# A change to a kernel

A Trainium2 kernel in raw Bass. Each change is traced through the code before it is run; then its result is given, and at the end why.

## The inputs

From the reference program:

~~~python
kernel_name = 'mk_adj_ffn_d1_adj_r2_368e29'
~~~

The reference program's inputs, by name, type and shape:

~~~text
x: float32 [2048, 256]
adj: int32 [2048, 2048]
L0_gnn_W_self: float32 [256, 256]
L0_gnn_b_self: float32 [256]
L0_gnn_W_nb: float32 [256, 256]
L0_gnn_b_nb: float32 [256]
L0_gnn_W_comb: float32 [512, 256]
L0_gnn_b_comb: float32 [256]
L0_ffn_gate_w: float32 [256, 8]
L0_ffn_gate_b: float32 [8]
L0_ffn_w1: float32 [8, 256, 1024]
L0_ffn_b1: float32 [8, 1024]
L0_ffn_w2: float32 [8, 1024, 256]
L0_ffn_b2: float32 [8, 256]
~~~

## The kernel

This version passes the check below. Parts that the changes do not touch are left out, as marked.

~~~python
from contextlib import ExitStack
import concourse.bass as bass
from concourse import mybir
F32 = mybir.dt.float32
F16 = mybir.dt.float16
BF16 = mybir.dt.bfloat16
I32 = mybir.dt.int32
U32 = mybir.dt.uint32
ALU = mybir.AluOpType
ACT = mybir.ActivationFunctionType
AX = mybir.AxisListType.X
RADD = bass.bass_isa.ReduceOp.add
AT = bass.IndirectOffsetOnAxis
P = 128
EPS = 1e-5
TOP_EXP = 15
def wait(eng, sem, value):
    if isinstance(value, int) and value <= 0:
        return
    eng.wait_ge(sem, value)
def gnn_moe_kernel(nc, x, adj, w_self, b_self, w_nb, b_nb, w_comb, b_comb,
                   gate_w, gate_b, w1, b1, w2, b2, out):
    N, D = x.shape
    E, _, I = w1.shape
    KD = D // P
    KI = I // P
    NT = N // P
    HJ = NT // 2
    SLOT_TILES = (2 * N + E * (P - 1)) // P
    BLOCKS = N // P
    ROW = D + 2
    assert NT == 2 * E and BLOCKS * E == P and KD == 2
    hrows = nc.dram_tensor("hrows", [N, ROW], F32, kind="Internal").ap()
    idtab = nc.dram_tensor("idtab", [P, P], I32, kind="Internal").ap()
    idtab_flat = idtab.rearrange("b (s a) -> (b s) a", a=1)
    with ExitStack() as ctx:
        def sb(name, shape, dt):
            return ctx.enter_context(nc.sbuf_tensor(name, shape, dt))
        def psum(name, shape, dt):
            return ctx.enter_context(nc.psum_tensor(name, shape, dt))
        def sem(name):
            return ctx.enter_context(nc.semaphore(name))
# ... lines 43 to 45 left out
        XH = sb("XH", [P, NT, D + 2], F16)
        XL = sb("XL", [P, NT, D], F16)
        adj_rows = sb("adj_rows", [P, 2, N], BF16)
        w_stage = sb("w_stage", [P, 2, KD * I], F32)
        maskT = sb("maskT", [P, 2, NT, P], F16)
        scr1 = W1L[:, E // 2:E].rearrange("p e k i -> p (e k i)").bitcast(F32)
        scr2 = W2S[:, 3 * E // 4:E].rearrange("p e k i -> p (e k i)").bitcast(F32)
        x0 = scr2.rearrange("p (t d) -> p t d", d=D)
# ... lines 54 to 62 left out
        ws_prod = sb("ws_prod", [P, KD, D], F32)
        wn_prod = sb("wn_prod", [P, KD, D], F32)
        bias = sb("bias", [P, D], F32)
        gw = sb("gw", [P, KD, E], F32)
        gb = sb("gb", [P, E], F32)
        bT = sb("bT", [P, NB], F32)
        b1T = bT[:, 0:E * KI].rearrange("p (e c) -> p e c", e=E)
        ident_f = sb("ident_f", [P, P], F32)
        ident_b = sb("ident_b", [P, P], BF16)
        ident_h = sb("ident_h", [P, P], F16)
        before = sb("before", [P, P], BF16)
        ones_b = sb("ones_b", [P, P], BF16)
        iota_e = sb("iota_e", [P, E], F32)
        expert_base = sb("expert_base", [P, E], F32)
        iota_p = sb("iota_p", [P, 1], F32)
        iota_f = sb("iota_f", [P, P], F32)
        slot_ids = sb("slot_ids", [P, NT * 2], I32)
        zero_ids = sb("zero_ids", [P, P], I32)
        minus_half = sb("minus_half", [P, NT], F32)
        ln_stat = sb("ln_stat", [P, NT, 6], F32)
# ... lines 83 to 90 stand in the diff
        h32 = sb("h32", [P, D], F32)
        hT = sb("hT", [P, KD, P], F32)
        hrow = sb("hrow", [P, 2, ROW], F32)
        deg = sb("deg", [P, 2], F32)
        rdeg = sb("rdeg", [P, 2], F32)
# ... lines 96 to 99 left out
        lg = sb("lg", [P, E], F32)
        lmax = sb("lmax", [P, 1], F32)
        lshift = sb("lshift", [P, E], F32)
        pexp = sb("pexp", [P, E], F32)
        psum_e = sb("psum_e", [P, 1], F32)
        prec = sb("prec", [P, 1], F32)
        prob = sb("prob", [P, E], F32)
        top = sb("top", [P, 8], F32)
        top_i = sb("top_i", [P, 8], U32)
        top_f = sb("top_f", [P, 2], F32)
        vdiff = sb("vdiff", [P, 1], F32)
# ... lines 111 to 118 stand in the diff
        dest = sb("dest", [P, 2], F32)
        dest_i = sb("dest_i", [P, 2, 2], I32)
        ssq = sb("ssq", [P, 2], F32)
        fro_now = sb("fro_now", [P, 2], F32)
        fro = sb("fro", [P, 2 * E], F32)
        half_exp = sb("half_exp", [P, 2 * E], I32)
        w_scale = sb("w_scale", [P, 2 * E], I32)
        w_inv = sb("w_inv", [P, 2 * E], I32)
# ... lines 127 to 129 left out
        h_half = sb("h_half", [P, E], I32)
        h_scale = sb("h_scale", [P, E], I32)
        h_inv = sb("h_inv", [P, E], I32)
# ... lines 133 to 156 left out
        ids_now = sb("ids_now", [P, 2, 2], I32)
        src_now = sb("src_now", [P, 2], I32)
        dst_now = sb("dst_now", [P, 2], I32)
        tile_choice = sb("tile_choice", [P, SLOT_TILES], F32)
        tile_expert = sb("tile_expert", [1, SLOT_TILES], I32)
# ... lines 162 to 165 left out
        b2_all = adj_rows[:].rearrange("p u n -> p (u n)").bitcast(F32).rearrange("p (e d) -> p e d", e=E)
        XL_flat = XL[:].rearrange("p t d -> p (t d)")
        mt_flat = maskT[:].rearrange("p u j s -> p (u j s)")
        xg = mt_flat[:, 0:4 * ROW].bitcast(F32).rearrange("p (b d) -> p b d", b=2)
        xgT = mt_flat[:, 2080:3104].rearrange("p (b j s) -> p b j s", b=2, j=4)
        yg = XL_flat[:, 0:1024].bitcast(F32).rearrange("p (b d) -> p b d", b=2)
        y32 = XL_flat[:, 1024:1536].bitcast(F32)
        gate = sb("gate", [P, SLOT_TILES], F32)
# ... lines 174 to 184 stand in the diff
        s_wcomb = sem("s_wcomb")
        s_small = sem("s_small")
        s_const = sem("s_const")
        s_set = sem("s_set")
        s_rstd = sem("s_rstd")
        s_xn = sem("s_xn")
        s_xh = sem("s_xh")
        s_xl = sem("s_xl")
# ... lines 193 to 203 left out
        s_adj = [sem(f"s_adj{u}") for u in range(2)]
        s_w = [sem(f"s_w{u}") for u in range(2)]
        s_x = [sem(f"s_xrow{u}") for u in range(2)]
        s_x1st = [sem(f"s_x1st{u}") for u in range(2)]
        s_hst = [sem(f"s_hst{u}") for u in range(2)]
        s_idst = [sem(f"s_idst{u}") for u in range(2)]
        s_tr = [sem("s_trA"), sem("s_trB")]
        s_mask = [sem("s_maskA"), sem("s_maskB")]
# ... lines 212 to 220 stand in the diff
        s_x1 = sem("s_x1")
        s_ln = sem("s_ln")
        s_ve = sem("s_ve")
        s_rs = sem("s_rs")
        s_h = sem("s_h")
# ... lines 226 to 231 stand in the diff
        s_vdiff = sem("s_vdiff")
        s_ediff = sem("s_ediff")
        s_meta = sem("s_meta")
        s_chosen = sem("s_chosen")
        s_rank = sem("s_rank")
        s_dest = sem("s_dest")
        s_hlo = sem("s_hlo")
        s_hhi = sem("s_hhi")
        s_sq = sem("s_sq")
        s_fro = sem("s_fro")
        s_scl = sem("s_scl")
        s_frc = sem("s_frc")
        s_scale = sem("s_scale")
        s_whi = sem("s_whi")
# ... lines 246 to 258 left out
        s_idn = sem("s_idn")
# ... lines 260 to 279 left out
        def stage_w(u):
            return w_stage[:, u].rearrange("p (k i) -> p k i", k=KD if u == 0 else KI)
        def wsplit(u, e):
            if u == 0:
                hi, lo = W1H[:, e], W1L[:, e]
# ... lines 285 to 298 stand in the diff
        def slot_steps(eng, step, new_round=None, rounds=(SLOT_TILES - 3) // 4, end=SLOT_TILES):
            step(0, 0, 0)
            step(1, 1, 0)
            with eng.Fori(0, rounds) as q:
                if new_round:
                    new_round()
                for j in range(4):
                    step(q * 4 + (2 + j), j % 2, q * 2 + (1 + j // 2))
            if new_round:
                new_round()
            for t in range(2 + 4 * rounds, end):
                step(t, t % 2, t // 2)
# ... lines 311 to 313 left out
        def _(sp):
            for g in range(4):
                sp.dma_start(x0[:, 4 * g:4 * g + 4], x_t[4 * g:4 * g + 4].rearrange("t p d -> p t d")).then_inc(s_xin[g], 16)
# ... lines 317 to 321 left out
            sp.dma_start(bias[:], b_comb.partition_broadcast(P)).then_inc(s_small, 16)
            sp.dma_start(gw[:], gate_w.rearrange("(k p) e -> p k e", p=P)).then_inc(s_small, 16)
            sp.dma_start(gb[:], gate_b.partition_broadcast(P)).then_inc(s_small, 16)
            sp.dma_start(b_rows[0:E * KI, :], b1.rearrange("e (c p) -> (e c) p", p=P)).then_inc(s_small, 16)
            def load_w(i, u, k):
                src = w1_t if u == 0 else w2_t
                e = k
                sp.dma_start(stage_w(u), src[bass.ds(e, 1)].rearrange("a p k i -> p (a k) i")).then_inc(s_w[u], 16)
            load_w(0, 0, 0)
            load_w(1, 1, 0)
            def step(s, u, k):
                if is_step(s, 0, NT - 1):
                    wait(sp, s_h, s - 1)
                    wait(sp, s_x1st[u], 16 * k)
                    sp.dma_start(x1[:, u], x_t[bass.ds(s, 1)].rearrange("t p d -> p (t d)")).then_inc(s_x[u], 16)
                if is_step(s, 1, NT - 2):
                    wait(sp, s_wlo, s)
                    load_w(s + 1, 1 - u, k + u)
# ... lines 340 to 346 stand in the diff
            graph_steps(sp, step)
            sp.wait_ge(s_tr[1], NT)
            sp.dma_start(b2_all, b2.rearrange("e d -> (e d)").partition_broadcast(P).rearrange("p (e d) -> p e d", e=E)).then_inc(s_b2, 16)
        @block.gpsimd
        def _(pool):
            for t in (ident_f, ident_b, ident_h):
                pool.memset(t[:], 0.0).then_inc(s_gps, 1)
            pool.memset(before[:], 1.0).then_inc(s_gps, 1)
# ... lines 355 to 357 left out
            def load_adj(s, u):
                pool.dma_start(adj_rows[:, u], adj_t[bass.ds(s, 1)].rearrange("t p j -> p (t j)")).then_inc(s_adj[u], 16)
            load_adj(0, 0)
            load_adj(1, 1)
            for t in (ident_f, ident_b, ident_h):
# ... lines 363 to 366 left out
            pool.memset(ones_b[:], 1.0).then_inc(s_const, 1)
            pool.memset(XH[:, :, D:D + 2], 1.0).then_inc(s_const, 1)
            pool.memset(chosen_sum[:], 0.0).then_inc(s_const, 1)
            pool.memset(minus_half[:], -0.5).then_inc(s_const, 1)
            pool.iota(iota_e[:], pattern=[[1, E]], base=0, channel_multiplier=0, allow_small_or_imprecise_dtypes=True).then_inc(s_const, 1)
            pool.iota(expert_base[:], pattern=[[N, E]], base=0, channel_multiplier=0, allow_small_or_imprecise_dtypes=True).then_inc(s_const, 1)
            pool.iota(expert_blk[:], pattern=[[BLOCKS, E]], base=0, channel_multiplier=0, allow_small_or_imprecise_dtypes=True).then_inc(s_const, 1)
            pool.iota(iota_p[:], pattern=[[0, 1]], base=0, channel_multiplier=1, allow_small_or_imprecise_dtypes=True).then_inc(s_const, 1)
            pool.iota(iota_f[:], pattern=[[1, P]], base=0, channel_multiplier=0, allow_small_or_imprecise_dtypes=True).then_inc(s_const, 1)
            pool.iota(slot_ids[:].rearrange("p (t c) -> p t c", c=2), pattern=[[2 * P, NT], [1, 2]], base=0, channel_multiplier=2).then_inc(s_const, 1)
            pool.wait_ge(s_const, 14)
            pool.wait_ge(s_set, NT + NT + 1)
            pool.tensor_tensor(ln_rs[:], ln_ve[:], minus_half[:], ALU.pow).then_inc(s_rstd, 1)
            pool.wait_ge(s_b1q, 2)
            pool.partition_all_reduce(b1fro[:], b1q[:], P, RADD).then_inc(s_b1f, 1)
# ... lines 382 to 389 stand in the diff
                    pool.nop(nofuse=True)
                    halves = hrow[:, u, 0:D].bitcast(F16)
                    pool.tensor_copy(halves[:, 0:D], h32[:]).then_inc(s_hhi, 1)
# ... lines 393 to 408 stand in the diff
                    pool.partition_all_reduce(fro_now[:, u:u + 1], ssq[:, u:u + 1], P, RADD).then_inc(s_fro, 1)
                if is_step(s, 1, NT):
# ... lines 411 to 425 stand in the diff
            pool.wait_ge(s_blk, 1)
            pool.indirect_dma_start(out=ids[0:SLOT_TILES, :], out_offset=None, in_=idtab,
                                    in_offset=AT(ap=blk_i[0:SLOT_TILES, 0:1], axis=0)).then_inc(s_ids, 16)
            for u in range(2):
                pool.wait_ge(s_hst[u], 16 * (NT // 2))
                pool.wait_ge(s_x1st[u], 16 * (NT // 2))
            pool.wait_ge(s_table, 1)
            def gather(t, u):
                pool.tensor_copy(src_now[:, u:u + 1], tile_src[:, bass.ds(t, 1)]).then_inc(s_src, 1)
                wait(pool, s_src, t + 1)
                pool.nop(nofuse=True)
                pool.indirect_dma_start(out=xg[:, u], out_offset=None, in_=hrows,
                                        in_offset=AT(ap=src_now[:, u:u + 1], axis=0)).then_inc(s_xg[u], 16)
            def gather_next(t, u):
                wait(pool, s_wsel, t - 1)
                pool.nop(nofuse=True)
# ... lines 442 to 447 left out
            def scatter(t, u):
                pool.tensor_copy(dst_now[:, u:u + 1], tile_dst[:, bass.ds(t, 1)]).then_inc(s_dst, 1)
# ... lines 450 to 455 left out
                pool.indirect_dma_start(out=out, out_offset=AT(ap=dst_now[:, u:u + 1], axis=0),
                                        in_=yg[:, u], in_offset=None, bounds_check=N - 1, oob_is_err=False,
                                        compute_op=ALU.add).then_inc(s_add, 16)
            def step(t, u, k):
                if is_step(t, 0, SLOT_TILES - 4):
                    gather_next(t + 3, 1 - u)
                if is_step(t, 1, SLOT_TILES):
                    scatter(t - 1, 1 - u)
            slot_steps(pool, step, rounds=(SLOT_TILES - 7) // 4, end=SLOT_TILES + 1)
            pool.wait_ge(s_add, 16 * SLOT_TILES)
        @block.scalar
        def _(act):
            act.wait_ge(s_const, 6)
            for i, (src, dst) in enumerate(((bank[2], selfT), (bank[3], nbT))):
                act.wait_ge(s_setT, i + 1)
                act.activation(dst, src[:].rearrange("p (k d) -> p k d", k=KD), ACT.Copy).then_inc(s_setTc, 1)
            for i, (src, dst) in enumerate(((bank[4], ws_prod), (bank[5], wn_prod))):
                act.wait_ge(s_setP, i + 1)
                act.activation(dst[:], src[:].rearrange("p (k d) -> p k d", k=KD), ACT.Copy).then_inc(s_setPc, 1)
            for g in range(4):
                act.wait_ge(s_xn, g + 1)
# ... lines 477 to 506 stand in the diff
            act.wait_ge(s_table, 1)
            def step(t, u, k):
                e = act.value_load(tile_expert[0:1, bass.ds(t, 1)], min_val=0, max_val=E - 1)
                for half in range(2):
                    wait(act, s_mm1[half], t + 1)
                    wait(act, s_hidl[half], t)
                    for c in range(4 * half, 4 * half + 4):
                        src = bank[1 + 2 * u + half][:, (c % 4) * P:(c % 4 + 1) * P]
                        ins = act.activation(act32[:, c], src, ACT.Relu, scale=scaleA[:, bass.ds(e, 1)],
                                             bias=biasA[:, bass.ds(e, 1), c:c + 1].rearrange("p a c -> p (a c)"))
                    ins.then_inc(s_act[half], 1)
            slot_steps(act, step)
        @block.vector
        def _(dve):
            n = 0
            for g in range(4):
                dve.wait_ge(s_xin[g], 16)
                for t in range(4 * g, 4 * g + 4):
                    dve.bn_stats(ln_stat[:, t], x0[:, t]).then_inc(s_set, 1)
                    n += 1
            dve.wait_ge(s_set, n)
            for t in range(NT):
                dve.bn_aggr(ln_mv[:, t], ln_stat[:, t]).then_inc(s_set, 1)
                n += 1
            dve.wait_ge(s_set, n)
            dve.tensor_scalar(ln_ve[:], ln_mv[:, :, 1], EPS, None, ALU.add).then_inc(s_set, 1)
            n += 1
            dve.wait_ge(s_b1T, 1)
            dve.tensor_copy(bT[:], bank[7][:, 0:NB]).then_inc(s_b1q, 1)
            dve.wait_ge(s_b1q, 1)
            dve.wait_ge(s_const, 6)
# ... lines 538 to 554 stand in the diff
            n += 1
# ... lines 556 to 588 stand in the diff
                    dve.scalar_tensor_tensor(out=lo, in0=stage_w(o),
# ... lines 590 to 636 stand in the diff
                                             op0=ALU.max, op1=ALU.add).then_inc(s_x1, 1)
                    wait(dve, s_x1, c + 1)
                    dve.bn_stats(st2[:], x1[:, o]).then_inc(s_ln, 1)
                    wait(dve, s_ln, base + 1)
                    dve.nop(nofuse=True)
# ... lines 642 to 659 stand in the diff
            def link(ins):
                nonlocal n
                ins.then_inc(s_tab, 1)
                n += 1
                dve.wait_ge(s_tab, n)
            link(dve.tensor_copy(cnt[:], cnt_ps))
            link(dve.tensor_scalar(cnt_i[:], cnt[:], float(P - 1), None, ALU.add))
            link(dve.tensor_scalar(tiles_i[:], cnt_i[:], 7, None, ALU.logical_shift_right))
            link(dve.tensor_copy(ntile[:], tiles_i[:]))
            src = ntile[:]
            for i, d in enumerate((1, 2, 4)):
                link(dve.tensor_copy(pfx[:, i, 0:d], src[:, 0:d]))
                link(dve.tensor_tensor(pfx[:, i, d:E], src[:, d:E], src[:, 0:E - d], ALU.add))
                src = pfx[:, i]
            link(dve.tensor_tensor(start_t[:], src, ntile[:], ALU.subtract))
            link(dve.tensor_scalar(past[:], src, iota_p[:], None, ALU.is_le))
# ... lines 676 to 684 left out
            def plink(ins):
                nonlocal m
                ins.then_inc(s_prm, 1)
# ... lines 688 to 741 left out
            def step(t, u, k):
                for half in range(2):
                    part = slice(4 * half, 4 * half + 4)
                    wait(dve, s_act[half], t + 1)
                    wait(dve, s_mm2, t - 1)
                    dve.tensor_copy(hid_h[:, u, part], act32[:, part]).then_inc(s_hidh[half], 1)
                    wait(dve, s_hidh[half], t + 1)
                    dve.tensor_tensor(hid_l[:, u, part], act32[:, part], hid_h[:, u, part], ALU.subtract).then_inc(s_hidl[half], 1)
                    if half == 0 and is_step(t, 0, SLOT_TILES - 2):
                        rows_turned(t + 1, 1 - u)
                if not isinstance(t, int) or t >= 1:
                    rows_out(t - 1, 1 - u)
# ... lines 754 to 756 left out
        def _(pe):
            pe.wait_ge(s_const, 14)
            pe.wait_ge(s_small, 96)
            pe.transpose(bank[7][:, 0:NB], b_rows, ident_f[0:NB, 0:NB]).then_inc(s_b1T, 1)
            pe.wait_ge(s_wself, 32)
            for src, dst in ((raw_self, bank[2]), (raw_nb, bank[3])):
                for kb in range(KD):
                    for ka in range(KD):
                        at = kb * D + ka * P
                        ins = pe.transpose(dst[:, at:at + P], src[:, ka, kb * P:(kb + 1) * P], ident_f[:])
                ins.then_inc(s_setT, 1)
            pe.wait_ge(s_wcomb, 16)
            for i, (src, dst) in enumerate(((selfT, bank[4]), (nbT, bank[5]))):
                pe.wait_ge(s_setTc, i + 1)
                for ka in range(KD):
                    for kb in range(KD):
                        ins = pe.matmul(dst[:, ka * D:(ka + 1) * D], src[:, kb, ka * P:(ka + 1) * P], raw_comb[:, i * KD + kb],
                                        start=(kb == 0), stop=(kb == KD - 1))
                ins.then_inc(s_setP, 1)
            pe.wait_ge(s_bcols, 2 * KD)
            for i in range(2 * KD):
                ins = pe.matmul(bank[6][:, 0:D], bias_cols[:, i], raw_comb[:, i], start=(i == 0), stop=(i == 2 * KD - 1))
            ins.then_inc(s_setP, 1)
# ... lines 780 to 839 stand in the diff
            pe.wait_ge(s_tokf, 1)
            R = SLOT_TILES
            for i in range(3):
                pe.transpose(bank[4][:, 64 * i:64 * i + R], tok_f[0:R, i], ident_f[0:R, 0:R])
            pe.transpose(bank[4][0:1, 192:192 + R], tcol[0:R, 2:3], ident_f[0:R, 0:R]).then_inc(s_tabT, 1)
            def turn_rows(t, u, k):
                wait(pe, s_xg[u], 16 * (k + 1))
                wait(pe, s_xgc, t)
                for j in range(4):
                    ins = pe.transpose(bank[0][:, 64 * j:64 * (j + 1)].bitcast(F16), xg[:, u, j * 64:(j + 1) * 64].bitcast(F16), ident_h[:])
                ins.then_inc(s_xgT, 1)
            def expert_of(t):
                return pe.value_load(tile_expert[0:1, bass.ds(t, 1)], min_val=0, max_val=E - 1)
            def up(e, t, u, c):
# ... lines 854 to 857 left out
                dst = bank[1 + 2 * u + c // 4][:, (c % 4) * P:(c % 4 + 1) * P]
                for kd in range(KD):
                    cols = slice(c * P, (c + 1) * P)
# ... lines 861 to 865 left out
                if c % 4 == 3:
                    ins.then_inc(s_mm1[c // 4], 1)
# ... lines 868 to 885 left out
            def step(t, u, k):
                nonlocal e_last
                e_now = expert_of(t)
                if e_last is None and is_step(t, 1, SLOT_TILES):
                    e_last = expert_of(t - 1)
                for c in range(KI):
                    up(e_now, t, u, c)
                    if is_step(t, 1, SLOT_TILES):
                        down(e_last, t - 1, 1 - u, c)
                    if c == 3 and is_step(t, 0, SLOT_TILES - 2):
                        turn_rows(t + 1, 1 - u, k + u)
                e_last = e_now
# ... lines 898 to 921 left out
~~~

## The check

Each version is built for the chip and then run in the instruction-level simulator with its race detector on. The run must end, and the outputs must be finite and agree with the reference within bounds. A version can fail by a data race, a semaphore race, a deadlock, NaN or inf, wrong values, a read of memory that it has not written, or a refusal by the build. The simulator fills memory that was never written with NaN and refuses most reads of bytes that still belong to an earlier tile. The race detector takes semaphore waits and drains, with what follows from them, as order. Queue order serves between TensorE's matmuls and transposes, except in the row-tile case below; on another engine it does not order a compute instruction's write after an earlier compute instruction's read, whatever the distance. It also counts as data races, when nothing orders them, two engines on one PSUM bank and 32-partition quadrant, reads included; two matmuls from different row tiles of one tiling mode into one bank and quadrant; and two Pool instructions in which different Q7 cores both read or both write the same 16 partitions, the cores being counted from each operand's start partition. A wait on an engine's compute instruction covers its earlier compute instructions. Most reads of SBUF or PSUM bytes last written under another tensor's name are refused, padding included.

## Change 1, to the kernel above

~~~diff
--- before.py
+++ after.py
@@ -83,8 +83,7 @@
         ln_mv = sb("ln_mv", [P, NT, 2], F32)
         ln_ve = sb("ln_ve", [P, NT], F32)
         ln_rs = sb("ln_rs", [P, NT], F32)
-        x32 = sb("x32", [P, D], F32)
-        aggn = sb("aggn", [P, D], F32)
+        mean_nb = sb("mean_nb", [P, D], F32)
         cT = sb("cT", [P, 4, P], F32)
         pre = sb("pre", [P, D], F32)
         x1 = sb("x1", [P, 2, D], F32)
@@ -111,8 +110,8 @@
         ediff = sb("ediff", [P, 1], F32)
         eplus = sb("eplus", [P, 1], F32)
         gate0 = sb("gate0", [P, 1], F32)
-        pick = sb("pick", [P, 2, E], F32)
-        chosen = sb("chosen", [P, E], BF16)
+        pick = sb("pick", [P, 2, 2, E], F32)
+        chosen = sb("chosen", [P, 2, E], BF16)
         chosen_sum = sb("chosen_sum", [P, E], BF16)
         place = sb("place", [P, E], F32)
         pjunk = sb("pjunk", [P, 2, E], F32)
@@ -174,11 +173,11 @@
         bank = [psum(f"bank{i}", [P, 512], F32) for i in range(8)]
         mask_ps = [bank[i][:].bitcast(BF16).rearrange("p (j s) -> p j s", s=P) for i in range(2)]
         agg_ps = [bank[2], bank[3]]
-        trx_ps = bank[4][:].rearrange("p (k s) -> p k s", s=P)
-        pre_ps = bank[5][:, 0:D]
+        deg_ps = bank[4][:, 0:2]
+        pre_ps = bank[5]
         hT_ps = bank[6][:, 0:D].rearrange("p (k s) -> p k s", s=P)
         lg_ps = bank[7][:, 0:E]
-        rank_ps = bank[7][:, 16:16 + E]
+        rank_ps = bank[4][:, 16:16 + E]
         cnt_ps = bank[7][:, 32:32 + E]
         s_xin = [sem(f"s_xin{g}") for g in range(4)]
         s_wself = sem("s_wself")
@@ -212,9 +211,7 @@
         s_agg = sem("s_agg")
         s_deg = sem("s_deg")
         s_rdeg = sem("s_rdeg")
-        s_aggn = sem("s_aggn")
-        s_x32 = sem("s_x32")
-        s_ct = sem("s_ct")
+        s_nb = sem("s_nb")
         s_ctc = sem("s_ctc")
         s_pre = sem("s_pre")
         s_prec = sem("s_prec")
@@ -226,6 +223,8 @@
         s_ht = sem("s_ht")
         s_htc = sem("s_htc")
         s_lg = sem("s_lg")
+        s_lgc = sem("s_lgc")
+        s_slot = sem("s_slot")
         s_gate = sem("s_gate")
         s_shift = sem("s_shift")
         s_pexp = sem("s_pexp")
@@ -285,14 +284,15 @@
             else:
                 hi, lo = W2S[:, e, :, 0:D], W2S[:, e, :, D:2 * D]
             return hi.rearrange("p a k i -> p (a k) i"), lo.rearrange("p a k i -> p (a k) i")
-        LAST = NT + 1
+        ROUTE_LAST = NT + 1
+        LAST = NT + 2
         def graph_steps(eng, step):
             for s in range(4):
                 step(s, s % 2, s // 2)
-            with eng.Fori(0, NT // 2 - 3) as q:
+            with eng.Fori(0, NT // 2 - 4) as q:
                 for u in range(2):
                     step(q * 2 + (4 + u), u, q + 2)
-            for s in range(NT - 2, NT + 2):
+            for s in range(NT - 4, LAST + 1):
                 step(s, s % 2, s // 2)
         def is_step(s, lo, hi):
             return not isinstance(s, int) or lo <= s <= hi
@@ -340,7 +340,7 @@
                 if is_step(s, 1, NT):
                     wait(sp, s_x1, s)
                     sp.dma_start(out_t[bass.ds(s - 1, 1)].rearrange("t p d -> p (t d)"), x1[:, 1 - u]).then_inc(s_x1st[1 - u], 16)
-                if is_step(s, 2, LAST):
+                if is_step(s, 2, ROUTE_LAST):
                     wait(sp, s_hlo, s - 1)
                     wait(sp, s_meta, s - 1)
                     sp.dma_start(hrows_t[bass.ds(s - 2, 1)].rearrange("t p d -> p (t d)"), hrow[:, u]).then_inc(s_hst[u], 16)
@@ -382,8 +382,19 @@
             pool.wait_ge(s_xl, 4)
             pool.wait_ge(s_xh, 4)
             pool.wait_ge(s_idz, 16)
+            pool.wait_ge(s_tr[1], 1)
+            load_adj(2, 0)
             def step(s, u, k):
-                if is_step(s, 2, LAST):
+                if is_step(s, 3, LAST):
+                    wait(pool, s_dest, s - 2)
+                    pool.nop(nofuse=True)
+                    pool.tensor_copy(ids_now[:, 1 - u], slot_ids[:, bass.ds((s - 3) * 2, 2)]).then_inc(s_idn, 1)
+                    wait(pool, s_idn, s - 2)
+                    pool.nop(nofuse=True)
+                    for c in range(2):
+                        pool.indirect_dma_start(out=idtab_flat, out_offset=AT(ap=dest_i[:, 1 - u, c:c + 1], axis=0),
+                                                in_=ids_now[:, 1 - u, c:c + 1], in_offset=None).then_inc(s_idst[1 - u], 16)
+                if is_step(s, 2, ROUTE_LAST):
                     wait(pool, s_hst[u], 16 * (k - 1))
                     pool.nop(nofuse=True)
                     wait(pool, s_h, s - 1)
@@ -393,16 +404,10 @@
                     wait(pool, s_hhi, s - 1)
                     pool.nop(nofuse=True)
                     pool.tensor_tensor(halves[:, D:2 * D], h32[:], halves[:, 0:D], ALU.subtract).then_inc(s_hlo, 1)
-                if is_step(s, 0, NT - 1):
-                    wait(pool, s_ct, s)
+                if is_step(s, 0, NT - 4):
+                    wait(pool, s_tr[1], s + 2)
                     pool.nop(nofuse=True)
-                    src_h = XH[:, bass.ds(s, 1), 0:D].rearrange("p a d -> p (a d)")
-                    src_l = XL[:, bass.ds(s, 1), :].rearrange("p a d -> p (a d)")
-                    pool.tensor_tensor(x32[:], src_h, src_l, ALU.add).then_inc(s_x32, 1)
-                if is_step(s, 0, NT - 3):
-                    wait(pool, s_tr[1], s + 1)
-                    pool.nop(nofuse=True)
-                    load_adj(s + 2, u)
+                    load_adj(s + 3, 1 - u)
                 if is_step(s, 0, NT - 1):
                     wait(pool, s_sq, s + 1)
                     pool.nop(nofuse=True)
@@ -411,15 +416,6 @@
                     wait(pool, s_ve, s)
                     pool.nop(nofuse=True)
                     pool.tensor_tensor(rs2[:, 1 - u:2 - u], ve2[:, 1 - u:2 - u], minus_half[:, 0:1], ALU.pow).then_inc(s_rs, 1)
-                if is_step(s, 2, LAST):
-                    wait(pool, s_dest, s - 1)
-                    pool.nop(nofuse=True)
-                    pool.tensor_copy(ids_now[:, u], slot_ids[:, bass.ds((s - 2) * 2, 2)]).then_inc(s_idn, 1)
-                    wait(pool, s_idn, s - 1)
-                    pool.nop(nofuse=True)
-                    for c in range(2):
-                        pool.indirect_dma_start(out=idtab_flat, out_offset=AT(ap=dest_i[:, u, c:c + 1], axis=0),
-                                                in_=ids_now[:, u, c:c + 1], in_offset=None).then_inc(s_idst[u], 16)
             graph_steps(pool, step)
             for u in range(2):
                 pool.wait_ge(s_idst[u], 32 * (NT // 2))
@@ -477,30 +473,32 @@
                 act.activation(XH[:, 4 * g:4 * g + 4, 0:D], x0[:, 4 * g:4 * g + 4], ACT.Copy).then_inc(s_xh, 1)
             def step(s, u, k):
                 if is_step(s, 1, NT):
-                    wait(act, s_rdeg, s)
-                    wait(act, s_ct, s - 1)
-                    act.activation(aggn[:], agg_ps[1 - u][:, 0:D], ACT.Copy, scale=rdeg[:, 1 - u:2 - u]).then_inc(s_aggn, 1)
-                    wait(act, s_ct, s)
+                    wait(act, s_agg, s)
                     wait(act, s_pre, s - 1)
-                    act.activation(cT[:], trx_ps, ACT.Copy).then_inc(s_ctc, 1)
-                if is_step(s, 2, LAST):
+                    act.activation(cT[:], agg_ps[1 - u][:].rearrange("p (k s) -> p k s", s=P), ACT.Copy).then_inc(s_ctc, 1)
+                    hi, _ = wsplit(1 - u, bass.ds(k if u else k - 1, 1))
+                    wait(act, s_scale, s)
+                    act.activation(hi, stage_w(1 - u), ACT.Copy,
+                                   scale=w_scale[:, bass.ds(s - 1, 1)].bitcast(F32)).then_inc(s_whi, 1)
+                if is_step(s, 0, NT - 1):
+                    junk, _ = wsplit(u, bass.ds(k, 1))
+                    wait(act, s_w[u], 16 * (k + 1))
+                    wait(act, s_frc, s - 1)
+                    act.activation(junk, stage_w(u), ACT.Square, accum_out=ssq[:, u:u + 1]).then_inc(s_sq, 1)
+                if is_step(s, 2, ROUTE_LAST):
                     wait(act, s_ht, s - 1)
                     wait(act, s_lg, s - 2)
                     act.activation(hT[:], hT_ps, ACT.Copy).then_inc(s_htc, 1)
-                if is_step(s, 0, NT - 1):
-                    hi, _ = wsplit(u, bass.ds(k, 1))
-                    wait(act, s_w[u], 16 * (k + 1))
-                    wait(act, s_fro, s - 1)
-                    act.activation(hi, stage_w(u), ACT.Square, accum_out=ssq[:, u:u + 1]).then_inc(s_sq, 1)
-                if is_step(s, 2, LAST):
+                if is_step(s, 1, NT):
+                    wait(act, s_pre, s)
+                    wait(act, s_rdeg, s)
+                    wait(act, s_prec, s - 1)
+                    act.activation(mean_nb[:], pre_ps[:, 0:D], ACT.Copy, scale=rdeg[:, 1 - u:2 - u]).then_inc(s_nb, 1)
+                if is_step(s, 2, ROUTE_LAST):
                     wait(act, s_shift, s - 1)
                     act.activation(pexp[:], lshift[:], ACT.Exp, accum_out=psum_e[:]).then_inc(s_pexp, 1)
                     wait(act, s_vdiff, s - 1)
                     act.activation(ediff[:], vdiff[:], ACT.Exp).then_inc(s_ediff, 1)
-                if is_step(s, 0, NT - 1):
-                    wait(act, s_scale, s + 1)
-                    act.activation(hi, stage_w(u), ACT.Copy,
-                                   scale=w_scale[:, bass.ds(s, 1)].bitcast(F32)).then_inc(s_whi, 1)
             graph_steps(act, step)
             act.wait_ge(s_param, 1)
             act.wait_ge(s_wlo, NT)
@@ -538,17 +536,20 @@
             for i in range(2 * KD):
                 dve.tensor_scalar(bias_cols[:, i], ones_b[:], bT[:, E * KI + i:E * KI + i + 1], None, ALU.mult).then_inc(s_bcols, 1)
             dve.wait_ge(s_rstd, 1)
-            for g in range(4):
-                for t in range(4 * g, 4 * g + 4):
-                    ins = dve.tensor_scalar(x0[:, t], x0[:, t], ln_mv[:, t, 0:1], ln_rs[:, t:t + 1], ALU.subtract, ALU.mult)
-                    if t % 4 < 3:
-                        ins.then_inc(s_set, 1)
-                        n += 1
-                ins.then_inc(s_xn, 1)
-                dve.wait_ge(s_set, n)
-                dve.wait_ge(s_xn, g + 1)
-                dve.wait_ge(s_xh, g + 1)
-                dve.tensor_tensor(XL[:, 4 * g:4 * g + 4], x0[:, 4 * g:4 * g + 4], XH[:, 4 * g:4 * g + 4, 0:D], ALU.subtract).then_inc(s_xl, 1)
+            for g in range(5):
+                if g < 4:
+                    for t in range(4 * g, 4 * g + 4):
+                        ins = dve.tensor_scalar(x0[:, t], x0[:, t], ln_mv[:, t, 0:1], ln_rs[:, t:t + 1], ALU.subtract, ALU.mult)
+                        if t % 4 < 3:
+                            ins.then_inc(s_set, 1)
+                            n += 1
+                    ins.then_inc(s_xn, 1)
+                if g >= 1:
+                    part = slice(4 * g - 4, 4 * g)
+                    dve.wait_ge(s_set, n)
+                    dve.wait_ge(s_xn, g)
+                    dve.wait_ge(s_xh, g)
+                    dve.tensor_tensor(XL[:, part], x0[:, part], XH[:, part, 0:D], ALU.subtract).then_inc(s_xl, 1)
             dve.wait_ge(s_setP, 3)
             dve.tensor_tensor(bias[:], bank[6][:, 0:D], bias[:], ALU.add).then_inc(s_bias, 1)
             dve.tensor_tensor(b1sq, bT[:, 0:E * KI], bT[:, 0:E * KI], ALU.mult).then_inc(s_set, 1)
@@ -556,33 +557,51 @@
             dve.wait_ge(s_set, n)
             dve.tensor_reduce(b1q[:], b1sq.rearrange("p (e c) -> p e c", e=E), AX, ALU.add).then_inc(s_b1q, 1)
             dve.wait_ge(s_bias, 1)
-            GATE = 15
+            GATE = 11
+            SLOT = 3
             LN = 2
+            def mask(s, u):
+                for half in range(2):
+                    wait(dve, s_tr[half], s + 1)
+                    wait(dve, s_agg, s - 1)
+                    dve.tensor_scalar(maskT[:, u, HJ * half:HJ * (half + 1)], mask_ps[half], 0.0, None,
+                                      ALU.is_gt).then_inc(s_mask[half], 1)
+            mask(0, 0)
             def step(s, u, k):
                 o = 1 - u
                 if is_step(s, 1, NT):
-                    wait(dve, s_agg, s)
-                    dve.tensor_scalar(deg[:, o:o + 1], agg_ps[o][:, D:D + 1], 1.0, None, ALU.max).then_inc(s_deg, 1)
-                    wait(dve, s_deg, s)
-                    dve.reciprocal(rdeg[:, o:o + 1], deg[:, o:o + 1]).then_inc(s_rdeg, 1)
-                if is_step(s, 2, LAST):
+                    col = bass.ds(s - 1, 1)
+                    wait(dve, s_fro, s)
+                    dve.tensor_scalar(half_exp[:, col], fro_now[:, o:o + 1].bitcast(I32), 24, None, ALU.logical_shift_right).then_inc(s_scl, 1)
+                    wait(dve, s_scl, s)
+                    dve.tensor_scalar(w_scale[:, col], half_exp[:, col], -float(2 ** 23), float((189 + TOP_EXP) * 2 ** 23),
+                                      ALU.mult, ALU.add).then_inc(s_scale, 1)
+                    dve.tensor_copy(fro[:, col], fro_now[:, o:o + 1]).then_inc(s_frc, 1)
+                if is_step(s, 2, ROUTE_LAST):
                     wait(dve, s_rs, s - 1)
                     wait(dve, s_ht, s - 2)
                     wait(dve, s_hlo, s - 2)
                     dve.tensor_scalar(h32[:], x1[:, u], mv2[:, u, 0:1], rs2[:, u:u + 1], ALU.subtract, ALU.mult).then_inc(s_h, 1)
-                if is_step(s, 0, NT - 1):
-                    for half in range(2):
-                        wait(dve, s_tr[half], s + 1)
-                        wait(dve, s_agg, s - 1)
-                        dve.tensor_scalar(maskT[:, u, HJ * half:HJ * (half + 1)], mask_ps[half], 0.0, None,
-                                          ALU.is_gt).then_inc(s_mask[half], 1)
-                    col = bass.ds(s, 1)
-                    wait(dve, s_fro, s + 1)
-                    dve.tensor_copy(fro[:, col], fro_now[:, u:u + 1]).then_inc(s_frc, 1)
-                    dve.tensor_scalar(half_exp[:, col], fro_now[:, u:u + 1].bitcast(I32), 24, None, ALU.logical_shift_right).then_inc(s_scl, 1)
-                    wait(dve, s_scl, s + 1)
-                    dve.tensor_scalar(w_scale[:, col], half_exp[:, col], -float(2 ** 23), float((189 + TOP_EXP) * 2 ** 23),
-                                      ALU.mult, ALU.add).then_inc(s_scale, 1)
+                if is_step(s, 1, NT):
+                    wait(dve, s_agg, s)
+                    wait(dve, s_nb, s - 2)
+                    dve.tensor_scalar(deg[:, o:o + 1], deg_ps[:, o:o + 1], 1.0, None, ALU.max).then_inc(s_deg, 1)
+                    wait(dve, s_deg, s)
+                    dve.reciprocal(rdeg[:, o:o + 1], deg[:, o:o + 1]).then_inc(s_rdeg, 1)
+                if is_step(s, 3, LAST):
+                    r, base = s - 3, (s - 3) * SLOT
+                    wait(dve, s_rank, r + 1)
+                    dve.tensor_tensor(place[:], rank_ps, expert_base[:], ALU.add).then_inc(s_slot, 1)
+                    dve.tensor_tensor(chosen_sum[:], chosen_sum[:], chosen[:, o], ALU.add).then_inc(s_slot, 1)
+                    wait(dve, s_slot, base + 1)
+                    for c in range(2):
+                        ins = dve.tensor_tensor_reduce(pjunk[:, c], place[:], pick[:, o, c], 1.0, 0.0, ALU.mult, ALU.add, dest[:, c:c + 1])
+                    ins.then_inc(s_slot, 1)
+                    wait(dve, s_slot, base + 3)
+                    wait(dve, s_idst[o], 32 * (k - 2 + u))
+                    dve.tensor_copy(dest_i[:, o], dest[:]).then_inc(s_dest, 1)
+                if is_step(s, 0, NT - 2):
+                    mask(s + 1, o)
                 if is_step(s, 1, NT):
                     hi, lo = wsplit(o, bass.ds(k if u else k - 1, 1))
                     wait(dve, s_whi, s)
@@ -590,47 +609,9 @@
                                              scalar=w_scale[:, bass.ds(s - 1, 1)].bitcast(F32),
                                              in1=hi,
                                              op0=ALU.mult, op1=ALU.subtract).then_inc(s_wlo, 1)
-                if is_step(s, 2, LAST):
-                    r = s - 2
-                    base, i = r * GATE, 0
-                    wait(dve, s_lg, r + 1)
-                    dve.tensor_tensor(lg[:], lg_ps, gb[:], ALU.add).then_inc(s_gate, 1)
-                    wait(dve, s_gate, base + 1)
-                    dve.tensor_reduce(lmax[:], lg[:], AX, ALU.max).then_inc(s_gate, 1)
-                    wait(dve, s_gate, base + 2)
-                    dve.tensor_scalar(lshift[:], lg[:], lmax[:], None, ALU.subtract).then_inc(s_shift, 1)
-                    wait(dve, s_pexp, r + 1)
-                    dve.reciprocal(prec[:], psum_e[:]).then_inc(s_gate, 1)
-                    wait(dve, s_gate, base + 3)
-                    dve.tensor_scalar(prob[:], pexp[:], prec[:], None, ALU.mult).then_inc(s_gate, 1)
-                    wait(dve, s_gate, base + 4)
-                    dve.nop(nofuse=True)
-                    dve.max(top[:], prob[:]).then_inc(s_gate, 1)
-                    wait(dve, s_gate, base + 5)
-                    dve.tensor_tensor(vdiff[:], top[:, 1:2], top[:, 0:1], ALU.subtract).then_inc(s_vdiff, 1)
-                    dve.max_index(top_i[:], top[:], prob[:]).then_inc(s_gate, 1)
-                    wait(dve, s_gate, base + 6)
-                    dve.tensor_copy(top_f[:], top_i[:, 0:2]).then_inc(s_gate, 1)
-                    wait(dve, s_gate, base + 7)
-                    for c in range(2):
-                        dve.tensor_scalar(pick[:, c], iota_e[:], top_f[:, c:c + 1], None, ALU.is_equal).then_inc(s_gate, 1)
-                    wait(dve, s_gate, base + 9)
-                    wait(dve, s_rank, r)
-                    dve.tensor_tensor(chosen[:], pick[:, 0], pick[:, 1], ALU.add).then_inc(s_chosen, 1)
-                    wait(dve, s_ediff, r + 1)
-                    dve.tensor_scalar(eplus[:], ediff[:], 1.0, None, ALU.add).then_inc(s_gate, 1)
-                    wait(dve, s_gate, base + 10)
-                    dve.reciprocal(gate0[:], eplus[:]).then_inc(s_gate, 1)
-                    wait(dve, s_gate, base + 11)
-                    wait(dve, s_hst[u], 16 * (k - 1))
-                    meta = hrow[:, u, D:ROW]
-                    dve.tensor_copy(meta[:, 0:1], gate0[:]).then_inc(s_gate, 1)
-                    dve.scalar_tensor_tensor(out=meta[:, 1:2], in0=ediff[:], scalar=-1.0, in1=gate0[:],
-                                             op0=ALU.add, op1=ALU.mult).then_inc(s_meta, 1)
-                if is_step(s, 1, NT):
                     c, base = s - 1, (s - 1) * LN
-                    wait(dve, s_pre, c + 1)
-                    dve.tensor_tensor(pre[:], pre_ps, bias[:], ALU.add).then_inc(s_prec, 1)
+                    wait(dve, s_nb, c + 1)
+                    dve.tensor_tensor(pre[:], mean_nb[:], pre_ps[:, D:2 * D], ALU.add).then_inc(s_prec, 1)
                     wait(dve, s_prec, c + 1)
                     wait(dve, s_x[o], 16 * (k + u))
                     dve.scalar_tensor_tensor(out=x1[:, o], in0=pre[:], scalar=0.0, in1=x1[:, o],
@@ -642,18 +623,43 @@
                     dve.bn_aggr(mv2[:, o], st2[:]).then_inc(s_ln, 1)
                     wait(dve, s_ln, base + 2)
                     dve.tensor_scalar(ve2[:, o:o + 1], mv2[:, o, 1:2], EPS, None, ALU.add).then_inc(s_ve, 1)
-                if is_step(s, 2, LAST):
-                    r, base = s - 2, (s - 2) * GATE
-                    wait(dve, s_rank, r + 1)
-                    dve.tensor_tensor(place[:], rank_ps, expert_base[:], ALU.add).then_inc(s_gate, 1)
-                    dve.tensor_tensor(chosen_sum[:], chosen_sum[:], chosen[:], ALU.add).then_inc(s_gate, 1)
-                    wait(dve, s_gate, base + 13)
+                if is_step(s, 2, ROUTE_LAST):
+                    r = s - 2
+                    base = r * GATE
+                    wait(dve, s_lg, r + 1)
+                    dve.tensor_tensor(lg[:], lg_ps, gb[:], ALU.add).then_inc(s_lgc, 1)
+                    wait(dve, s_lgc, r + 1)
+                    dve.tensor_reduce(lmax[:], lg[:], AX, ALU.max).then_inc(s_gate, 1)
+                    wait(dve, s_gate, base + 1)
+                    dve.tensor_scalar(lshift[:], lg[:], lmax[:], None, ALU.subtract).then_inc(s_shift, 1)
+                    wait(dve, s_pexp, r + 1)
+                    dve.reciprocal(prec[:], psum_e[:]).then_inc(s_gate, 1)
+                    wait(dve, s_gate, base + 2)
+                    dve.tensor_scalar(prob[:], pexp[:], prec[:], None, ALU.mult).then_inc(s_gate, 1)
+                    wait(dve, s_gate, base + 3)
+                    dve.nop(nofuse=True)
+                    dve.max(top[:], prob[:]).then_inc(s_gate, 1)
+                    wait(dve, s_gate, base + 4)
+                    dve.tensor_tensor(vdiff[:], top[:, 1:2], top[:, 0:1], ALU.subtract).then_inc(s_vdiff, 1)
+                    dve.max_index(top_i[:], top[:], prob[:]).then_inc(s_gate, 1)
+                    wait(dve, s_gate, base + 5)
+                    dve.tensor_copy(top_f[:], top_i[:, 0:2]).then_inc(s_gate, 1)
+                    wait(dve, s_gate, base + 6)
                     for c in range(2):
-                        ins = dve.tensor_tensor_reduce(pjunk[:, c], place[:], pick[:, c], 1.0, 0.0, ALU.mult, ALU.add, dest[:, c:c + 1])
-                    ins.then_inc(s_gate, 1)
-                    wait(dve, s_gate, base + 15)
-                    wait(dve, s_idst[u], 32 * (k - 1))
-                    dve.tensor_copy(dest_i[:, u], dest[:]).then_inc(s_dest, 1)
+                        dve.tensor_scalar(pick[:, u, c], iota_e[:], top_f[:, c:c + 1], None, ALU.is_equal).then_inc(s_gate, 1)
+                    wait(dve, s_gate, base + 8)
+                    wait(dve, s_rank, r - 1)
+                    dve.tensor_tensor(chosen[:, u], pick[:, u, 0], pick[:, u, 1], ALU.add).then_inc(s_chosen, 1)
+                    wait(dve, s_ediff, r + 1)
+                    dve.tensor_scalar(eplus[:], ediff[:], 1.0, None, ALU.add).then_inc(s_gate, 1)
+                    wait(dve, s_gate, base + 9)
+                    dve.reciprocal(gate0[:], eplus[:]).then_inc(s_gate, 1)
+                    wait(dve, s_gate, base + 10)
+                    wait(dve, s_hst[u], 16 * (k - 1))
+                    meta = hrow[:, u, D:ROW]
+                    dve.tensor_copy(meta[:, 0:1], gate0[:]).then_inc(s_gate, 1)
+                    dve.scalar_tensor_tensor(out=meta[:, 1:2], in0=ediff[:], scalar=-1.0, in1=gate0[:],
+                                             op0=ALU.add, op1=ALU.mult).then_inc(s_meta, 1)
             graph_steps(dve, step)
             dve.wait_ge(s_cnt, 1)
             n = 0
@@ -780,60 +786,66 @@
             pe.wait_ge(s_setPc, 2)
             pe.wait_ge(s_bias, 1)
             pe.wait_ge(s_b1q, 1)
+            def transpose_rows(s, u, k):
+                wait(pe, s_adj[u], 16 * (k + 1))
+                for half in range(2):
+                    wait(pe, s_mask[half], s)
+                    for j in range(HJ):
+                        at = (half * HJ + j) * P
+                        ins = pe.transpose(mask_ps[half][:, j], adj_rows[:, u, at:at + P], ident_b[:])
+                    ins.then_inc(s_tr[half], 1)
             def aggregate(s, u, half):
                 for j in range(HJ * half, HJ * (half + 1)):
                     if isinstance(s, int) and s == 0 and j % 4 == 0:
                         pe.wait_ge(s_xl, j // 4 + 1)
-                    pe.matmul(agg_ps[u][:, 0:D + 1], maskT[:, u, j], XH[:, j, 0:D + 1], start=(j == 0), stop=False)
-                    ins = pe.matmul(agg_ps[u][:, 0:D], maskT[:, u, j], XL[:, j], start=False, stop=(j == NT - 1))
-                return ins
+                    for kd in range(KD):
+                        cols = slice(kd * P, (kd + 1) * P)
+                        pe.matmul(agg_ps[u][:, cols], XH[:, j, cols], maskT[:, u, j], start=(j == 0 and kd == 0), stop=False)
+                        pe.matmul(agg_ps[u][:, cols], XL[:, j, cols], maskT[:, u, j], start=False, stop=(j == NT - 1 and kd == KD - 1))
+                    pe.matmul(deg_ps[:, u:u + 1], maskT[:, u, j], XH[:, j, D:D + 1], start=(j == 0), stop=(j == NT - 1))
+            transpose_rows(0, 0, 0)
             def step(s, u, k):
+                if is_step(s, 3, LAST):
+                    wait(pe, s_chosen, s - 2)
+                    wait(pe, s_dest, s - 3)
+                    pe.matmul(rank_ps, before[:], chosen[:, 1 - u], start=True, stop=False)
+                    pe.matmul(rank_ps, ones_b[:], chosen_sum[:], start=False, stop=True).then_inc(s_rank, 1)
                 if is_step(s, 0, NT - 1):
-                    wait(pe, s_adj[u], 16 * (k + 1))
-                    for half in range(2):
-                        wait(pe, s_mask[half], s)
-                        for j in range(HJ):
-                            at = (half * HJ + j) * P
-                            ins = pe.transpose(mask_ps[half][:, j], adj_rows[:, u, at:at + P], ident_b[:])
-                        ins.then_inc(s_tr[half], 1)
-                if is_step(s, 1, NT):
-                    wait(pe, s_aggn, s)
-                    wait(pe, s_x32, s)
+                    wait(pe, s_mask[0], s + 1)
                     wait(pe, s_ctc, s - 1)
-                    for i, src in enumerate((aggn, x32)):
-                        for kd in range(KD):
-                            ins = pe.transpose(trx_ps[:, i * KD + kd], src[:, kd * P:(kd + 1) * P], ident_f[:])
-                    ins.then_inc(s_ct, 1)
-                if is_step(s, 2, LAST):
+                    wait(pe, s_rdeg, s - 1)
+                    aggregate(s, u, 0)
+                if is_step(s, 0, NT - 2):
+                    transpose_rows(s + 1, 1 - u, k + u)
+                if is_step(s, 0, NT - 1):
+                    wait(pe, s_mask[1], s + 1)
+                    aggregate(s, u, 1)
+                    for kd in range(KD):
+                        cols = slice(kd * P, (kd + 1) * P)
+                        dst = agg_ps[u][:, D + kd * P:D + (kd + 1) * P]
+                        pe.matmul(dst, XH[:, bass.ds(s, 1), cols].rearrange("p a d -> p (a d)"), ident_h[:], start=True, stop=False)
+                        ins = pe.matmul(dst, XL[:, bass.ds(s, 1), cols].rearrange("p a d -> p (a d)"), ident_h[:], start=False, stop=True)
+                    ins.then_inc(s_agg, 1)
+                if is_step(s, 2, ROUTE_LAST):
                     wait(pe, s_h, s - 1)
                     wait(pe, s_htc, s - 2)
                     for kd in range(KD):
                         ins = pe.transpose(hT_ps[:, kd], h32[:, kd * P:(kd + 1) * P], ident_f[:])
                     ins.then_inc(s_ht, 1)
-                if is_step(s, 0, NT - 1):
-                    wait(pe, s_mask[0], s + 1)
-                    wait(pe, s_aggn, s - 1)
-                    aggregate(s, u, 0)
-                if is_step(s, 2, LAST):
+                if is_step(s, 1, NT):
+                    wait(pe, s_ctc, s)
+                    wait(pe, s_prec, s - 1)
+                    for kd in range(KD):
+                        pe.matmul(pre_ps[:, 0:D], cT[:, kd], wn_prod[:, kd], start=(kd == 0), stop=(kd == KD - 1))
+                    for kd in range(KD):
+                        pe.matmul(pre_ps[:, D:2 * D], cT[:, KD + kd], ws_prod[:, kd], start=(kd == 0), stop=False)
+                    pe.matmul(pre_ps[:, D:2 * D], ident_f[:], bias[:], start=False, stop=True).then_inc(s_pre, 1)
+                if is_step(s, 2, ROUTE_LAST):
                     wait(pe, s_htc, s - 1)
-                    wait(pe, s_dest, s - 2)
+                    wait(pe, s_lgc, s - 2)
                     for kd in range(KD):
                         ins = pe.matmul(lg_ps, hT[:, kd], gw[:, kd], start=(kd == 0), stop=(kd == KD - 1))
                     ins.then_inc(s_lg, 1)
-                if is_step(s, 1, NT):
-                    wait(pe, s_ctc, s)
-                    wait(pe, s_prec, s - 1)
-                    for i in range(2 * KD):
-                        prod = wn_prod if i < KD else ws_prod
-                        ins = pe.matmul(pre_ps, cT[:, i], prod[:, i % KD], start=(i == 0), stop=(i == 2 * KD - 1))
-                    ins.then_inc(s_pre, 1)
-                if is_step(s, 2, LAST):
-                    wait(pe, s_chosen, s - 1)
-                    pe.matmul(rank_ps, before[:], chosen[:], start=True, stop=False)
-                    pe.matmul(rank_ps, ones_b[:], chosen_sum[:], start=False, stop=True).then_inc(s_rank, 1)
-                if is_step(s, 0, NT - 1):
-                    wait(pe, s_mask[1], s + 1)
-                    aggregate(s, u, 1).then_inc(s_agg, 1)
             graph_steps(pe, step)
             pe.wait_ge(s_dest, NT)
             pe.matmul(cnt_ps, ones_b[:], chosen_sum[:], start=True, stop=True).then_inc(s_cnt, 1)
~~~

### Trace

1. Hunks in order.
   - `x32` and `aggn` go and `mean_nb` is added. `pick` and `chosen` become two-slot.
   - PSUM: `deg_ps = bank[4][:, 0:2]`, `rank_ps = bank[4][:, 16:16 + E]`, and `pre_ps` is all of bank 5.
   - Semaphores: `s_aggn`, `s_x32` and `s_ct` go; `s_nb`, `s_lgc` and `s_slot` come.
   - `graph_steps`: LAST is NT + 2, and the Fori has NT//2 - 4 rounds.
   - SP stores move to ROUTE_LAST.
   - Pool: adjacency tile 2 is preloaded, the id scatter moves to steps 3..LAST, and the x32 add goes.
   - ACT: `cT` comes straight from `agg_ps`, the weight scaling moves one step later, and `mean_nb` is new.
   - DVE: XL is staggered, `mask` runs one step ahead, and scale, degree, slot and gate blocks are reordered.
   - PE: transposed aggregation, degree matmuls in bank 4, self rows into the agg bank, rank at the head of the step.

2. Loop bounds. With KD == 2, D = 256. The XL/XH code over 4 groups of 4 gives NT = 16, so E = 8. Steps 0..3 are printed, the Fori has 4 rounds giving steps 4..11, then steps 12..18 follow. All of 0..18 are covered once. In the Fori, q*2+(4+u) has k = q+2, which is s//2. A step number held in a register makes every `is_step` true, and steps 4..11 lie inside every range used, the narrowest being 0..NT-4 = 12. This closes.

3. Adjacency. Tiles 0 and 1 load early. `load_adj(2, 0)` waits for `s_tr[1]` >= 1, after the transposes of tile 0. In step s, `wait(pool, s_tr[1], s + 2)` covers tile s+1 before tile s+3 goes into slot 1-u. At s = 12 tile 15 is loaded. PE waits for 16*(k+1): tile 1 gives k = 0, and tile 2 from step 1 gives k+u = 1, so 32. The counts agree.

4. Can the queues lock? PE step s needs mask s+1, made by DVE step s-1; `s_chosen` s-2, made by DVE step s-1; and `s_ctc` s-1, made by ACT step s-1. DVE step s needs `s_rank` s-2, which heads PE step s, then `s_tr` s+2, from PE step s after `aggregate(s, u, 0)`. ACT step s needs `s_scale` s, which DVE writes early in step s from Pool step s-1. Pool step s waits first for `s_dest` s-2, which DVE step s produces from `s_rs` s-1 (Pool step s-1) and `s_rank`. `s_nb` s then comes from ACT after `s_pre` s on PE. No cycle appears.

5. Accumulation bits in the agg bank. The first matmul has start at j == 0, kd == 0. It clears the whole 2 KiB bank, and kd = 1 then overwrites where bits are clear and accumulates after. The self-row groups start at columns 256 and 384 once the first group is over; the Trainium skill's page on PSUM says a start clears bits and not data, so the aggregated columns survive. Bank 5 likewise closes its first group before the second starts. In bank 4 the rank group closes before the degree group opens, and the degree group spans both halves with no other start in bank 4. Values hold.

6. New operands: `deg_ps` matmuls use F16 `maskT` and F16 `XH[:, j, D:D + 1]`, memset to 1.0 under `s_const` 14. The bias matmul is F32 by F32, behind `s_bias`. `mean_nb` is written by ACT under `s_nb` before DVE reads it, and `wait(act, s_prec, s - 1)` protects its reuse. All are legal and written.

7. Slot counts. Per route, `place`, `chosen_sum` and the last reduce increment `s_slot`: 3, equal to SLOT. GATE: lmax 1, prec 2, prob 3, max 4, max_index 5, top_f 6, picks 7 and 8, eplus 9, gate0 10, meta 11. This equals 11.

8. Bank 5 users: PE writes after `s_prec` s-1; ACT reads after `s_pre` s; DVE reads `pre_ps[:, D:2 * D]` after `s_nb` s. Every pair is ordered.

9. Bank 7: the logits matmul waits for `s_lgc` s-2, which the DVE read of `lg_ps` increments. The old wait on `s_dest` is not needed there because rank has left the bank.

10. Bank 4: is each DVE read kept apart from PE writes? The DVE degree read in step s is `dve.tensor_scalar(deg[:, o:o + 1], deg_ps[:, o:o + 1], ...)`, after `wait(dve, s_agg, s)`. On PE, step s begins right after that same increment, and `aggregate(s, u, 0)` waits for `s_mask[0]` s+1, `s_ctc` s-1 and `s_rdeg` s-1. Trip s = 1: PE finishes step 0 and `s_agg` is 1. DVE may read column 0 of bank 4. PE needs `s_mask[0]` >= 2, given by `mask(1, 1)` in DVE step 0, ahead of the degree read; `s_ctc` >= 0 and `s_rdeg` >= 0 are skipped. PE then writes `deg_ps[:, 1:2]`, the same bank and all four quadrants. `s_mask[1]` >= 2 in the second half also comes from step 0. Nothing orders that write against the DVE read.

11. Middle trip s = 6: DVE reads column 1 after `s_agg` 6. PE step 6 waits for `s_rdeg` 5, the previous tile's reciprocal, so column 0 may be written meanwhile. The wait protects reuse of the same column, not the bank. The same holds for `place`: DVE reads `rank_ps` after `s_rank` 4, while PE goes from that rank matmul straight to degree matmuls in bank 4. The rank matmul's own waits, `s_chosen` 4 and `s_dest` 3, are met in DVE step 5, so it too can meet the degree read of step 6. The skill's PSUM page states that a different address in the same bank and quadrant still collides, and asks for guarding by bank and quadrant.

12. Forecast: counts, addresses and values hold and no deadlock shows. The fault met first should be the unordered pair on bank 4 at step 1, the DVE degree read against PE's degree matmuls, present on every schedule as a missing edge. The rank read from step 3 on repeats it.

Verdict before the run: it fails with a data race (chance of passing: 5 in 100).

### Result

The version failed with a data race.

~~~text
PsumBankConflict: PSUM bank conflict (core 0): DVE READ(bank4) and the earlier PE WRITE(bank4) both use PSUM bank 4, partitions 0-31, and nothing orders them: the earlier instruction is PE instruction #157 and engine DVE is only synchronized with PE instructions through #137.
Prior Instruction I-3243 :  PE Matmult out=[dt.float32@bank4_set+1:[[512, 128], [1, 1]]] in=[dt.float16@XH_set+1030:[[4128, 128], [1, 1]], dt.float16@maskT_set+2432:[[4096, 128], [1, 128]]] start_tensor_calc=False stop_tensor_calc=False tile_size=(128, 128) tile_position=(0, 0) 
Current Instruction I-1765 : DVE TensorScalarPtr wait:S[s_agg]>=1 out=[dt.float32@deg_set:[[2, 128], [1, 1]]] in=[dt.float32@bank4_set:[[512, 128], [1, 1]], 1] op0=AluOpType.max reverse0=False op1=AluOpType.bypass reverse1=False apply_transpose=False is_tensor_scalar_addr=False is_scalar_tensor_tensor=False is_tensor_tensor_scan=False negate_second_output=False  update:S[s_deg]++1
~~~

## Trying a fix

Trace step 10 found this pair: DVE, holding only `s_agg` >= 1, reads degree column 0 while PE instruction #157 writes column 1 (`bank4_set+1`); DVE is synchronized through #137 only. Step 11's rank pairs share the fault. PE must wait for both DVE reads, by bank.

~~~diff
--- before.py
+++ after.py
@@ -806,4 +806,6 @@
             transpose_rows(0, 0, 0)
             def step(s, u, k):
+                if is_step(s, 1, NT):
+                    wait(pe, s_deg, s)
                 if is_step(s, 3, LAST):
                     wait(pe, s_chosen, s - 2)
@@ -814,5 +816,5 @@
                     wait(pe, s_mask[0], s + 1)
                     wait(pe, s_ctc, s - 1)
-                    wait(pe, s_rdeg, s - 1)
+                    wait(pe, s_dest, s - 2)
                     aggregate(s, u, 0)
                 if is_step(s, 0, NT - 2):
~~~

Bank 4 becomes a chain: degree read, rank matmul, `place` read, degree matmuls. `s_deg` s and `s_dest` s-2 come from early DVE step s, which needs PE only up to the rank matmul, so no cycle shows. The guard stops at NT, the total of `s_deg`; the removed `s_rdeg` wait is implied. The remaining risk is a second fault, in left-out lines or in the reordered blocks, which the early stop hid. Chance of passing: 84 in 100.

The patched version passed the check.

The run confirms that the patched version ends with right values and no race in the simulator; it was not run on a chip. It cures both kinds of pair on bank 4, though neither wait was tested alone. `s_dest` waits for the `dest_i` copy, later than the `place` read needs. The patch gives up overlap between early DVE step s and PE's aggregation, including matmuls outside bank 4.

## Why change 1 failed

The rule is printed in the check and in the Trainium skill's PSUM page: two engines must be ordered per bank and 32-partition quadrant, not per address. Before the change the degree was column D of `agg_ps[u]`, one bank per slot, which PE reused only after `s_aggn`, behind the degree read. Rank was in bank 7, behind `s_dest`. By that page an overlap on a chip raises `PSUM_COLLISION`, and colliding reads mostly return wrong data.

The trace in hindsight. Step 10 decided it, with the same step 1 pair that the message names. One sentence of step 10 does not hold as a general claim: for s of 2 or more, PE step s does not begin right after the `s_agg` increment, because the `pre_ps` matmuls and, from PE step 2 on, the `hT` and logits work follow that increment within the same step. It holds for s = 1, the reported pair, and the verdict does not depend on the rest.

The first run settles the degree pair only. The rank conflicts of step 11 follow from the code but were not reported, since the run stopped at the first pair. The patched version orders them too, by `s_deg` s ahead of the rank matmul and `s_dest` s-2 ahead of the degree matmuls.

The order of step 4 and the values of step 5 were first exercised to the end by the patched version. It passed with the two new waits, and the accumulation groups of step 5 are unchanged in it. NT = 16 in step 2 was inferred from the printed groups of four, and it fits the partition step of 4096 that the message prints for `maskT`, which is 2 * NT * 128.

To carry over. When an accumulator moves into a PSUM bank that other groups or the other half of a double buffer use, check each access by one engine against every access by another engine anywhere in that bank and quadrant, reads against reads included. A wait on the reader of the same column, one tile back, does not cover the neighbouring column.
